# First-tile transpose split over two PSUM banks, with a second completion semaphore, in a raw-Bass macaron block (FFN, attention, FFN)

A Trainium2 kernel in raw Bass, reviewed for correctness before it was run.

## The reference

~~~python
import numpy as np
import jax
import jax.numpy as jnp
def _softmax(x, axis=-1):
    return jax.nn.softmax(x, axis=axis)
def _gelu(x):
    return jax.nn.gelu(x, approximate=True)
def _silu(x):
    return jax.nn.silu(x)
def _sigmoid(x):
    return jax.nn.sigmoid(x)
def _layernorm(x, axis=-1, eps=1e-05):
    m = jnp.mean(x, axis=axis, keepdims=True)
    v = jnp.var(x, axis=axis, keepdims=True)
    return (x - m) / jnp.sqrt(v + eps)
def _scatter_add(tgt, idx, src, axis=0):
    return tgt.at[idx].add(src)
def _segment_sum(src, seg, n):
    return jax.ops.segment_sum(src, seg, n)
kernel_name = 'mk_macaron_d1_jaxref_r8_9c7f76'
def setup_inputs(seed: int=0):
    np.random.seed(seed)
    _w = jnp.asarray
    def _L0_attn_setup():
        import jax, jax.numpy as jnp
        import numpy as np
        D = 128
        B = 4
        S = 512
        LN_EPS = 1e-05
        def _layer_norm(x, gamma, beta):
            mu = jnp.mean(x, axis=-1, keepdims=True)
            var = jnp.mean(jnp.square(x - mu), axis=-1, keepdims=True)
            return (x - mu) * jax.lax.rsqrt(var + LN_EPS) * gamma + beta
        key = jax.random.key(seed)
        ks = jax.random.split(key, 5)
        scale = 1.0 / np.sqrt(D)
        return {'hidden_states': jax.random.normal(ks[0], (B, S, D), dtype=jnp.float32), 'attention_mask': jnp.ones((B, S), dtype=jnp.int32), 'Wk': jax.random.normal(ks[1], (D, D), dtype=jnp.float32) * scale, 'bk': jnp.zeros((D,), dtype=jnp.float32), 'Wka': jax.random.normal(ks[2], (D, D), dtype=jnp.float32) * scale, 'bka': jnp.zeros((D,), dtype=jnp.float32), 'Wv': jax.random.normal(ks[3], (D, D), dtype=jnp.float32) * scale, 'bv': jnp.zeros((D,), dtype=jnp.float32), 'gamma': jnp.ones((D,), dtype=jnp.float32), 'beta': jnp.zeros((D,), dtype=jnp.float32)}
    _L0_attn_in = _L0_attn_setup()
    def _L0_ffn_setup():
        import jax, jax.numpy as jnp
        import numpy as np
        D_IN, D_HID = (128, 512)
        def _ternary(key, shape):
            return jax.random.randint(key, shape, -1, 2).astype(jnp.float32)
        def _tlin(x, w, s):
            return jnp.einsum('bsi,oi->bso', x, w) * s
        key = jax.random.key(seed)
        ks = jax.random.split(key, 12)
        inv = lambda fan: 1.0 / np.sqrt(fan).astype(np.float32)
        return {'x': jax.random.normal(ks[0], (4, 256, D_IN), dtype=jnp.float32), 'w1_w': _ternary(ks[1], (D_HID, D_IN)), 'w1_s': jax.random.uniform(ks[2], (D_HID,), dtype=jnp.float32) * inv(D_IN), 'w2_w': _ternary(ks[3], (D_HID, D_IN)), 'w2_s': jax.random.uniform(ks[4], (D_HID,), dtype=jnp.float32) * inv(D_IN), 'h1_w': _ternary(ks[5], (D_HID, D_HID)), 'h1_s': jax.random.uniform(ks[6], (D_HID,), dtype=jnp.float32) * inv(D_HID), 'h2_w': _ternary(ks[7], (D_HID, D_HID)), 'h2_s': jax.random.uniform(ks[8], (D_HID,), dtype=jnp.float32) * inv(D_HID), 'w3_w': _ternary(ks[9], (D_IN, D_HID)), 'w3_s': jax.random.uniform(ks[10], (D_IN,), dtype=jnp.float32) * inv(D_HID)}
    _L0_ffn_in = _L0_ffn_setup()
    _d = {'L0_attn_hidden_states': _L0_attn_in['hidden_states'], 'L0_attn_attention_mask': _L0_attn_in['attention_mask'], 'L0_attn_Wk': _L0_attn_in['Wk'], 'L0_attn_bk': _L0_attn_in['bk'], 'L0_attn_Wka': _L0_attn_in['Wka'], 'L0_attn_bka': _L0_attn_in['bka'], 'L0_attn_Wv': _L0_attn_in['Wv'], 'L0_attn_bv': _L0_attn_in['bv'], 'L0_attn_gamma': _L0_attn_in['gamma'], 'L0_attn_beta': _L0_attn_in['beta'], 'L0_ffn_w1_w': _L0_ffn_in['w1_w'], 'L0_ffn_w1_s': _L0_ffn_in['w1_s'], 'L0_ffn_w2_w': _L0_ffn_in['w2_w'], 'L0_ffn_w2_s': _L0_ffn_in['w2_s'], 'L0_ffn_h1_w': _L0_ffn_in['h1_w'], 'L0_ffn_h1_s': _L0_ffn_in['h1_s'], 'L0_ffn_h2_w': _L0_ffn_in['h2_w'], 'L0_ffn_h2_s': _L0_ffn_in['h2_s'], 'L0_ffn_w3_w': _L0_ffn_in['w3_w'], 'L0_ffn_w3_s': _L0_ffn_in['w3_s']}
    _x0 = _d['L0_attn_hidden_states']
    _d['L0_attn_hidden_states'] = jax.random.normal(jax.random.fold_in(jax.random.key(seed), 1), (16, 256, 128), dtype=_x0.dtype)
    del _x0
    return _d
def reference(L0_attn_hidden_states, L0_attn_attention_mask, L0_attn_Wk, L0_attn_bk, L0_attn_Wka, L0_attn_bka, L0_attn_Wv, L0_attn_bv, L0_attn_gamma, L0_attn_beta, L0_ffn_w1_w, L0_ffn_w1_s, L0_ffn_w2_w, L0_ffn_w2_s, L0_ffn_h1_w, L0_ffn_h1_s, L0_ffn_h2_w, L0_ffn_h2_s, L0_ffn_w3_w, L0_ffn_w3_s):
    def _L0_attn_ref(hidden_states, attention_mask, Wk, bk, Wka, bka, Wv, bv, gamma, beta):
        import jax, jax.numpy as jnp
        import numpy as np
        D = 128
        B = 4
        S = 512
        LN_EPS = 1e-05
        def _layer_norm(x, gamma, beta):
            mu = jnp.mean(x, axis=-1, keepdims=True)
            var = jnp.mean(jnp.square(x - mu), axis=-1, keepdims=True)
            return (x - mu) * jax.lax.rsqrt(var + LN_EPS) * gamma + beta
        h = _layer_norm(hidden_states, gamma, beta)
        d_model = h.shape[-1]
        keys = jnp.einsum('bsd,ed->bse', h, Wk) + bk
        values = jnp.einsum('bsd,ed->bse', h, Wv) + bv
        key_att = jnp.einsum('bsd,ed->bse', keys, Wka) + bka
        keys_weight = jnp.exp(key_att / jnp.sqrt(jnp.asarray(d_model, h.dtype)))
        keys_weight = keys_weight / jnp.cumsum(keys_weight, axis=1)
        pooled_keys = jnp.cumsum(keys_weight * keys, axis=1)
        return pooled_keys * values
    def _L0_ffn_ref(x, w1_w, w1_s, w2_w, w2_s, h1_w, h1_s, h2_w, h2_s, w3_w, w3_s):
        import jax, jax.numpy as jnp
        import numpy as np
        D_IN, D_HID = (128, 512)
        def _ternary(key, shape):
            return jax.random.randint(key, shape, -1, 2).astype(jnp.float32)
        def _tlin(x, w, s):
            return jnp.einsum('bsi,oi->bso', x, w) * s
        h = jax.nn.silu(_tlin(x, w1_w, w1_s)) * _tlin(x, w2_w, w2_s)
        h = jax.nn.gelu(_tlin(h, h1_w, h1_s), approximate=False)
        h = jax.nn.gelu(_tlin(h, h2_w, h2_s), approximate=False)
        return _tlin(h, w3_w, w3_s)
    x = L0_attn_hidden_states
    x = x + 0.5 * _L0_ffn_ref(_layernorm(x, axis=-1), L0_ffn_w1_w, L0_ffn_w1_s, L0_ffn_w2_w, L0_ffn_w2_s, L0_ffn_h1_w, L0_ffn_h1_s, L0_ffn_h2_w, L0_ffn_h2_s, L0_ffn_w3_w, L0_ffn_w3_s)
    x = x + _L0_attn_ref(_layernorm(x, axis=-1), L0_attn_attention_mask, L0_attn_Wk, L0_attn_bk, L0_attn_Wka, L0_attn_bka, L0_attn_Wv, L0_attn_bv, L0_attn_gamma, L0_attn_beta)
    x = x + 0.5 * _L0_ffn_ref(_layernorm(x, axis=-1), L0_ffn_w1_w, L0_ffn_w1_s, L0_ffn_w2_w, L0_ffn_w2_s, L0_ffn_h1_w, L0_ffn_h1_s, L0_ffn_h2_w, L0_ffn_h2_s, L0_ffn_w3_w, L0_ffn_w3_s)
    return x
_drawn_inputs = setup_inputs
def setup_inputs(seed=0):
    import zlib
    import numpy as np
    out = dict(_drawn_inputs(seed))
    spreads = {'L0_attn_bk': (0.0, 0.1),
     'L0_attn_bka': (0.0, 0.1),
     'L0_attn_bv': (0.0, 0.1),
     'L0_attn_gamma': (1.0, 0.2),
     'L0_attn_beta': (0.0, 0.1)}
    factors = {}
    for name, (base, spread) in spreads.items():
        noise = np.random.default_rng([zlib.crc32(name.encode()), seed]).standard_normal(out[name].shape)
        drawn = base * np.exp(spread * noise) if base else spread * noise
        out[name] = jnp.asarray(drawn.astype(out[name].dtype))
    for name, factor in factors.items():
        out[name] = (out[name] * factor).astype(out[name].dtype)
    return out
~~~

## The kernel before

This version failed with a data race:

~~~text
PsumBankConflict: PSUM bank conflict (core 0): Activation READ(xt_ps) and the earlier DVE READ(xt_ps) both use PSUM bank 7, partitions 0-31, and nothing orders them: the earlier instruction is DVE instruction #17 and engine Activation is only synchronized with DVE instructions through #15. Two engines may not access one 2048-byte PSUM bank within the same 32-partition quadrant at the same time, reads included and whether or not their bytes overlap (here partitions 0-127 on DVE and 0-127 on Activation): the bank is one single-ported RAM per partition and the hardware does not arbitrate. On trn2 the NEFF runs to completion and NRT reports TRAINIUM_NC_ERROR_TYPE_PSUM_COLLISION (NRT_EXEC_COMPLETED_WITH_ERR, code 1004), a colliding read can return corrupted data and a colliding Activation or DVE write is mostly dropped; measured for every pairing of a PE write, an Activation read or write and a DVE read or write in one block, clean across quadrants and across banks. Order the two with a semaphore wait, or put them on different banks. (neuron-cc's scheduler fences such pairs, in a pass concourse does not run; Tile serializes the accesses to each PSUM bank.)
Prior Instruction I-3054 : DVE TensorCopy wait:S[s_t]>=1 out=[dt.float32@xn_first_set+256:[[512, 128], [1, 256]]] in=[dt.float32@xt_ps_set+256:[[512, 128], [1, 256]]]  update:S[s_xlo]++1
[cut]
~~~

~~~python
from contextlib import ExitStack
import concourse.bass as bass
from concourse import mybir
P = 128
F32 = mybir.dt.float32
F32R = mybir.dt.float32r
I32 = mybir.dt.int32
U16 = mybir.dt.uint16
ALU = mybir.AluOpType
ACT = mybir.ActivationFunctionType
AX_X = mybir.AxisListType.X
TOK = 512
SUB = TOK // P
ACT_Z = 2
EPS = 1e-5
WARM_UP = 10
VEC = {"s1": (0, 4), "s2": (4, 4), "sh1": (8, 4), "sh2": (12, 4), "s3": (16, 1),
       "gamma": (17, 1), "beta": (18, 1), "bk": (19, 1), "bka": (20, 1), "bv": (21, 1)}
NVEC = 22
START = {
    "PE": (
        "",
        "t p1.0 p1.1 p1.2 p1.3 flag:sum",
    ),
    "ACT": (
        "zwait z",
        "t hi:h1.0 hi:h1.1 tanh.0 bits:h2.0 tanh.1 high1.0 bits:h2.1 tanh.2 high1.1 bits:w3 tanh.3 high1.2 high1.3",
    ),
    "DVE": (
        "stats aggr veps scales bits:w1 norm",
        "bits:w2 t bits:h1.0 bits:h1.1 bits:h1.2 gate.0 bits:h1.3 up.0 gate.1 up.1 bits:h2.2 bits:h2.3 "
        "flag:raise gate.2 flag:copy up.2 gate.3 up.3 low1.3 stats aggr veps",
    ),
}
FIRST_STEP = {
    "PE": "p2a.0 p2a.1 p2b.0 p2b.1 p2.2 p2.3 t p1.0 p1.1 p3.0 p1.2 p3.1 p1.3 p3.2 p3.3",
    "ACT": "gelu2.0 high2.0 gelu2.1 high2.1 1:zwait 1:z gelu2.2 high2.2 t gelu2.3 tanh.0 high2.3 tanh.1 high1.0 "
           "gelu3.0 high1.1 tanh.2 high3.0 gelu3.1 tanh.3 high1.2 high3.1 high1.3 zwait gelu3.2 z high3.2 gelu3.3 "
           "high3.3",
    "DVE": "low2.0 1:norm low2.1 low2.2 t low2.3 gate.0 up.0 gate.1 up.1 low1.0 low1.1 gate.2 up.2 low3.0 gate.3 "
           "up.3 stats low1.2 low3.1 aggr low1.3 veps low3.2 norm low3.3",
}
ORDER = {
    "PE": (
        "p2.0 p2.1 t p2.2 p1.0 p1.1 p2.3 a:t p1.2 p4 p1.3 a:keys p3.0 p3.1 dt a:logits p3.2 p3.3",
        "t p2.0 p2.1 p1.0 p1.1 p4 p2.2 a:values p2.3 b:t dt p1.2 p1.3 a:dt p3.0 b:keys p3.1 p3.2 p3.3 "
        "b:logits",
        "p4 p2.0 p2.1 t p2.2 p1.0 dt b:values p1.1 p2.3 p1.2 b:dt p3.0 p1.3 p3.1 p3.2 p3.3",
        "p2.0 p2.1 t p2.2 p1.0 p2.3 p1.1 p1.2 p4 p3.0 p3.1 p1.3 p3.2 dt p3.3",
    ),
    "ACT": (
        "gelu2.0 t high2.0 gelu2.1 high2.1 a:zwait gelu2.2 tanh.0 a:z high2.2 tanh.1 gelu2.3 a:t tanh.2 "
        "high1.0 zwait high2.3 high1.1 z tanh.3 high1.2 p4 a:keys gelu3.0 high1.3 high3.0 gelu3.1 a:logits "
        "high3.1 gelu3.2 gelu3.3 high3.2 high3.3",
        "t b:zwait gelu2.0 gelu2.1 b:z high2.0 tanh.0 high2.1 gelu2.2 p4 tanh.1 high2.2 gelu2.3 high1.0 b:t "
        "high1.1 high2.3 tanh.2 tanh.3 b:keys gelu3.0 high1.2 gelu3.1 high3.0 high3.1 high1.3 gelu3.2 "
        "high3.2 zwait gelu3.3 high3.3 b:logits z",
        "gelu2.0 p4 high2.0 gelu2.1 t high2.1 tanh.0 gelu2.2 high2.2 tanh.1 gelu2.3 high1.0 high2.3 high1.1 "
        "tanh.2 gelu3.0 high3.0 tanh.3 gelu3.1 high3.1 high1.2 gelu3.2 high3.2 high1.3 gelu3.3 zwait "
        "high3.3 z",
        "gelu2.0 t gelu2.1 high2.0 high2.1 tanh.0 gelu2.2 high2.2 gelu2.3 high2.3 tanh.1 tanh.2 high1.0 "
        "gelu3.0 zwait high1.1 p4 high3.0 gelu3.1 tanh.3 high1.2 high3.1 gelu3.2 high1.3 high3.2 gelu3.3 z "
        "high3.3",
    ),
    "DVE": (
        "a:stats a:aggr a:veps t low2.0 a:norm stats low2.1 gate.0 up.0 aggr veps gate.1 low2.2 up.1 gate.2 "
        "low1.0 up.2 low2.3 low1.1 gate.3 up.3 low1.2 norm dt low3.0 low1.3 b:stats a:cumsum b:aggr b:veps "
        "low3.1 a:recip.0 low3.2 low3.3",
        "t a:recip.1 a:weight b:norm gate.0 low2.0 a:weight_keys up.0 low2.1 a:pool a:values gate.1 low2.2 "
        "up.1 dt low1.0 low1.1 low2.3 gate.2 up.2 gate.3 a:dt stats up.3 aggr veps low3.0 low3.1 low3.2 "
        "norm low1.2 low3.3 low1.3 b:cumsum b:recip.0",
        "b:recip.1 low2.0 t b:weight low2.1 b:weight_keys gate.0 b:pool dt up.0 gate.1 b:values low2.2 up.1 "
        "low2.3 low1.0 b:dt gate.2 stats up.2 gate.3 low3.0 low1.1 aggr up.3 veps low3.1 low1.2 low1.3 norm "
        "low3.2 low3.3",
        "stats t low2.0 aggr low2.1 gate.0 veps up.0 low2.2 low2.3 gate.1 norm up.1 low1.0 low1.1 gate.2 "
        "up.2 low3.0 gate.3 up.3 low1.2 low3.1 low1.3 dt low3.2 low3.3",
    ),
}
POOL_FIRST = 3
AHEAD = {"stats": 2, "aggr": 2, "veps": 2, "norm": 2, "zwait": 2, "z": 2, "t": 1, "p1": 1, "tanh": 1, "gate": 1,
         "up": 1, "high1": 1, "low1": 1, "p4": -1, "dt": -1}
def macaron_block(nc, x, w1t, w2t, h1t, h2t, w3t, wkt, wkat, wvt, vecs, out, seq):
    D = wkt.shape[0]
    ntok = x.shape[1] // D * P
    HID = w1t.shape[1]
    MC = HID // P
    NT = ntok // TOK
    NB = ntok // P
    SCALE = float(D) ** -0.5
    assert D == P and TOK % seq == 0
    with ExitStack() as ctx:
        def sb(name, shape, dt=F32):
            return ctx.enter_context(nc.sbuf_tensor(name, shape, dt))
        def bank(name):
            return ctx.enter_context(nc.psum_tensor(name, [P, TOK], F32))
        def sem(name):
            return ctx.enter_context(nc.semaphore(name))
        x_sb = sb("x_sb", [P, 2 * NB * D])
        vec = sb("vec", [P, NVEC])
        names = {"w1": (1, HID), "w2": (1, HID), "h1": (MC, HID), "h2": (MC, HID), "w3": (MC, D)}
        raw = {n: sb(f"raw_{n}", [P, k * m]) for n, (k, m) in names.items()}
        whi = {n: sb(f"hi_{n}", [P, k * m], F32R) for n, (k, m) in names.items()}
        wk = sb("wk", [P, D])
        wka = sb("wka", [P, D])
        wv = sb("wv", [P, D])
        ident = sb("ident", [P, P])
        ones = sb("ones", [P, seq])
        half = sb("half", [P, SUB])
        s1_half = sb("s1_half", [P, MC])
        s12_half = sb("s12_half", [P, MC])
        s3_half = sb("s3_half", [P, 1])
        bka_s = sb("bka_s", [P, 1])
        parts = [(n, k) for n in ("w1", "w2", "h1", "h2", "w3") for k in range(MC if n[0] == "h" else 1)]
        bits = sb("bits", [P, len(parts)])
        seen = sb("seen", [P, HID])
        inexact = sb("inexact", [P, 1])
        flag_i = sb("flag_i", [P, 1], I32)
        stats = sb("stats", [P, SUB, 6])
        mv = sb("mv", [P, SUB, 2])
        veps = sb("veps", [P, SUB])
        fence = sb("fence", [P, 1])
        primed = sb("primed", [P, 1])
        neg_mean = sb("neg_mean", [P, SUB])
        rstd = sb("rstd", [P, SUB])
        nmr = sb("nmr", [P, SUB])
        z = sb("z", [P, TOK])
        xn_first = sb("xn_first", [P, TOK])
        xn_hi = sb("xn_hi", [P, TOK], F32R)
        xn_lo = sb("xn_lo", [P, TOK], F32R)
        tanh_b = [sb(f"tanh_{i}", [P, TOK]) for i in range(2)]
        gate_b = [sb(f"gate_{i}", [P, TOK]) for i in range(2)]
        full1 = [sb(f"full1_{i}", [P, TOK]) for i in range(2)]
        full23 = [sb(f"full23_{i}", [P, TOK]) for i in range(2)]
        act_hi = {n: sb(f"act{n}_hi", [P, MC, TOK], F32R) for n in (1, 2, 3)}
        act_lo = {n: sb(f"act{n}_lo", [P, MC, TOK], F32R) for n in (1, 2, 3)}
        delta = sb("delta", [P, TOK])
        adelta = sb("adelta", [P, TOK])
        h_t = sb("h_t", [P, TOK])
        keys = sb("keys", [P, TOK])
        kw = sb("kw", [P, TOK])
        csum = sb("csum", [P, TOK])
        rcsum = sb("rcsum", [P, TOK])
        wgt = sb("wgt", [P, TOK])
        wgt_keys = sb("wgt_keys", [P, TOK])
        pooled = sb("pooled", [P, TOK])
        gate_ps = [bank(f"gate_ps{i}") for i in range(2)]
        up_ps = [bank(f"up_ps{i}") for i in range(2)]
        hid_ps = [bank(f"hid_ps{i}") for i in range(2)]
        y_ps = bank("y_ps")
        xt_ps = bank("xt_ps")
        s_x0, s_x1t, s_xr, s_vec, s_w1, s_w2, s_w3, s_watt, s_out = (
            sem(n) for n in ("s_x0", "s_x1t", "s_xr", "s_vec", "s_w1", "s_w2", "s_w3", "s_watt", "s_out"))
        s_h1 = [sem(f"s_h1_{k}") for k in range(MC)]
        s_h2 = [sem(f"s_h2_{k}") for k in range(MC)]
        s_const = sem("s_const")
        s_small = sem("s_small")
        s_whi = {n: sem(f"s_whi_{n}") for n in names}
        s_bits = sem("s_bits")
        s_inexact = sem("s_inexact")
        s_bn, s_mv, s_ve, s_pow, s_z, s_t = (sem(n) for n in ("s_bn", "s_mv", "s_ve", "s_pow", "s_z", "s_t"))
        s_nmr, s_za = sem("s_nmr"), sem("s_za")
        s_xhi, s_xlo = sem("s_xhi"), sem("s_xlo")
        s_fps = sem("s_fps")
        s_flag = sem("s_flag")
        s_p1, s_tanh, s_gate, s_full1 = (sem(n) for n in ("s_p1", "s_tanh", "s_gate", "s_full1"))
        s_p = {n: sem(f"s_p{n}") for n in (2, 3)}
        s_gelu = {n: sem(f"s_gelu{n}") for n in (2, 3)}
        s_hi = {n: sem(f"s_hi{n}") for n in (1, 2, 3)}
        s_lo = {n: sem(f"s_lo{n}") for n in (1, 2, 3)}
        s_p4, s_delta, s_dt, s_x1 = (sem(n) for n in ("s_p4", "s_delta", "s_dt", "s_x1"))
        s_ht, s_key, s_keysb, s_att, s_kw, s_val = (
            sem(n) for n in ("s_ht", "s_key", "s_keysb", "s_att", "s_kw", "s_val"))
        s_cs, s_rc, s_wg, s_wgk, s_pool, s_adelta, s_at, s_x2 = (
            sem(n) for n in ("s_cs", "s_rc", "s_wg", "s_wgk", "s_pool", "s_adelta", "s_at", "s_x2"))
        def act_z(t):
            return 1 if isinstance(t, int) and t == 0 else ACT_Z
        def loaded(n, k):
            return {"w1": s_w1, "w2": s_w2, "w3": s_w3, "h1": s_h1[k], "h2": s_h2[k]}[n]
        def part(of, n, k):
            return of[n][:, k * HID:(k + 1) * HID]
        def col(name, m=0):
            return vec[:, VEC[name][0] + m:VEC[name][0] + m + 1]
        def wblk(parts, name, k, m):
            n = names[name][1]
            return parts[name][:, k * n + m * P:k * n + (m + 1) * P]
        def xblk(t, j):
            return x_sb[:, bass.ds(t * TOK + j * P, P)]
        def gate_home(T, m):
            return y_ps if isinstance(T, int) and (T, m) == (0, 2) else gate_ps[m % 2]
        def up_home(T, m):
            return hid_ps[1] if isinstance(T, int) and (T, m) == (0, 2) else up_ps[m % 2]
        def low_halves(n, k):
            return part(raw, n, k).bitcast(U16).rearrange("p (c two) -> p c two", two=2)[:, :, 0]
        block = ctx.enter_context(nc.Block())
        @block.sync
        def _(eng):
            def xload(t0, t1, s):
                eng.dma_start(x_sb[:, t0 * TOK:t1 * TOK], x[:, t0 * TOK:t1 * TOK]).then_inc(s, 16)
            xload(0, 1, s_x0)
            eng.dma_start(raw["w2"][:, :], w2t).then_inc(s_w2, 16)
            for k in (0, 2):
                eng.dma_start(part(raw, "h1", k), h1t[:, k * HID:(k + 1) * HID]).then_inc(s_h1[k], 16)
            xload(1, 2, s_x1t)
            for k in range(MC):
                eng.dma_start(part(raw, "h2", k), h2t[:, k * HID:(k + 1) * HID]).then_inc(s_h2[k], 16)
            eng.dma_start(raw["w3"][:, :], w3t).then_inc(s_w3, 16)
            eng.wait_ge(s_h2[MC - 1], 16)
            eng.wait_ge(s_w3, 16)
            xload(2, NT, s_xr)
            for dst, src in ((wk, wkt), (wka, wkat), (wv, wvt)):
                eng.dma_start(dst[:, :], src).then_inc(s_watt, 16)
            with eng.Fori(0, NT) as t:
                eng.wait_ge(s_x1, t + (NT + 1))
                eng.dma_start(out[:, bass.ds(t * TOK, TOK)],
                              x_sb[:, bass.ds(t * TOK + NT * TOK, TOK)]).then_inc(s_out, 16)
            eng.wait_ge(s_out, 16 * NT)
        @block.gpsimd
        def _(eng):
            for s in (s_adelta, s_x2, s_wgk, s_za):
                eng.sem_inc(s, 1)
            eng.memset(ident[:, :], 0.0).then_inc(s_const, 1)
            eng.memset(ones[:, :], 1.0).then_inc(s_const, 1)
            eng.memset(half[:, :], -0.5).then_inc(s_const, 1)
            eng.wait_ge(s_const, 3)
            eng.affine_select(out=ident[:, :], in_=ident[:, :], compare_op=ALU.not_equal, fill=1.0,
                              base=0, pattern=[[-1, P]], channel_multiplier=1).then_inc(s_const, 1)
            def norm(n):
                eng.wait_ge(s_ve, n + 1)
                eng.wait_ge(s_za, n + 1)
                eng.tensor_tensor(rstd[:, :], veps[:, :], half[:, :], ALU.pow).then_inc(s_pow, 1)
                eng.wait_ge(s_pow, n + 1)
                eng.tensor_tensor(nmr[:, :], neg_mean[:, :], rstd[:, :], ALU.mult).then_inc(s_nmr, 1)
            def hi(n, k):
                eng.wait_ge(loaded(n, k), 16)
                eng.tensor_copy(part(whi, n, k), part(raw, n, k)).then_inc(s_whi[n], 1)
            def low1(m):
                eng.wait_ge(s_hi[1], m + 1)
                eng.tensor_tensor(act_lo[1][:, m, :], full1[m % 2][:, :], act_hi[1][:, m, :].bitcast(F32),
                                  ALU.subtract).then_inc(s_lo[1], 1)
            norm(0)
            hi("h1", 2)
            hi("h1", 3)
            hi("w1", 0)
            hi("w2", 0)
            hi("h2", 0)
            for m in range(POOL_FIRST):
                low1(m)
                hi("h2", m + 1)
            norm(1)
            hi("w3", 0)
            with eng.Fori(2, 3 * NT) as n:
                norm(n)
        GROUP, ATT = 3, 2
        FIRST = 2
        LOOPS = NT // ATT
        assert FIRST + GROUP * LOOPS + 2 == 2 * NT
        def schedule(engine, emit, start):
            def step(i, order, L):
                for item in order.split():
                    which, _, stage = item.rpartition(":")
                    stage, _, chunk = stage.partition(".")
                    chunk = int(chunk) if chunk else None
                    if which in ("hi", "bits", "flag"):
                        emit(which, chunk, stage, L)
                    elif which.isdigit():
                        emit(stage, chunk, int(which), L)
                    elif which and L is not None:
                        emit("att_" + stage, chunk, ATT * L + "ab".index(which), L)
                    elif not which:
                        t = i + AHEAD.get(stage, 0)
                        if not isinstance(t, int) or 0 <= t < 2 * NT:
                            emit(stage, chunk, t, L)
            eng, orders = {"PE": nc.tensor, "ACT": nc.scalar, "DVE": nc.vector}[engine], ORDER[engine]
            if start:
                step(-2, START[engine][0], None)
                step(-1, START[engine][1], None)
                return
            step(0, FIRST_STEP[engine], None)
            for i in range(1, FIRST):
                step(i, orders[GROUP], None)
            with eng.Fori(0, LOOPS) as L:
                for s in range(GROUP):
                    step(GROUP * L + (FIRST + s), orders[s], L)
            for i in range(2 * NT - 2, 2 * NT + 1):
                step(i, orders[GROUP], None)
        class Uses:
            def __init__(self, start, per_loop):
                self.n, self.per_loop, self.loop_base = start, per_loop, None
            def peek(self, L):
                if L is not None and self.loop_base is None:
                    self.loop_base = self.n
                if L is None and self.loop_base is not None:
                    assert self.n == self.loop_base + self.per_loop
                    self.n, self.loop_base = self.n + (LOOPS - 1) * self.per_loop, None
                return self.n if L is None else L * self.per_loop + self.n
            def next(self, L):
                n = self.peek(L)
                self.n += 1
                return n
        @block.tensor
        def _(eng):
            def products(ps, blocks, done, general, first=True, last=True):
                seq_ = []
                for name, k, m, hi, lo in blocks:
                    for a, ready in (hi, lo):
                        if general:
                            seq_.append((wblk(raw, name, k, m), a.bitcast(F32), ready))
                        else:
                            seq_.append((wblk(whi, name, k, m), a, ready))
                for n, (w, a, ready) in enumerate(seq_):
                    if ready is not None:
                        eng.wait_ge(*ready)
                    mm = eng.matmul(ps, w, a, start=(first and n == 0), stop=(last and n == len(seq_) - 1))
                if done is not None:
                    mm.then_inc(done, 1)
            def layer(n, T, k, wait):
                c = MC * T + k + 1
                return ((act_hi[n][:, k, :], (s_hi[n], c) if wait else None),
                        (act_lo[n][:, k, :], (s_lo[n], c) if wait else None))
            def transpose4(dst, src, done):
                for j in range(SUB):
                    mm = eng.transpose(dst[:, j * P:(j + 1) * P], src[:, j * P:(j + 1) * P], ident[:, :])
                mm.then_inc(done, 1)
            def p1(T, m, general):
                c = MC * T + m
                if isinstance(T, int) and T == 1 and m == 0:
                    eng.wait_ge(s_whi["w1"], 1)
                    eng.wait_ge(s_whi["w2"], 1)
                if isinstance(T, int) and (T, m) == (1, 0):
                    eng.wait_ge(s_full1, 1)
                else:
                    eng.wait_ge(s_full1, c - 1)
                hi, lo = (xn_hi[:, :], (s_xhi, T + 1)), (xn_lo[:, :], (s_xlo, T + 1))
                if m > 0:
                    hi, lo = (hi[0], None), (lo[0], None)
                products(gate_ps[m % 2][:, :], [("w1", 0, m, hi, lo)], None, general)
                products(up_ps[m % 2][:, :], [("w2", 0, m, (hi[0], None), (lo[0], None))], s_p1, general)
            def p1_first(m):
                if m == 0:
                    eng.wait_ge(s_w1, 16)
                    eng.wait_ge(s_w2, 16)
                    eng.wait_ge(s_xhi, 1)
                    eng.wait_ge(s_xlo, 1)
                if m == 3:
                    eng.wait_ge(s_full1, 2)
                eng.matmul(gate_home(0, m)[:, :], wblk(raw, "w1", 0, m), xn_first[:, :], start=True, stop=True)
                eng.matmul(up_home(0, m)[:, :], wblk(raw, "w2", 0, m), xn_first[:, :], start=True,
                           stop=True).then_inc(s_p1, 1)
            def p23(n, T, m, general, ks=range(MC)):
                prev, w = (1, "h1") if n == 2 else (2, "h2")
                first, last = ks[0] == 0, ks[-1] == MC - 1
                if isinstance(T, int) and T == 0 and m == 0 and first:
                    eng.wait_ge(s_whi[w], MC)
                if isinstance(T, int) and (n, T, m) == (2, 0, 1) and first:
                    eng.wait_ge(s_full1, 3)
                if not first:
                    pass
                elif n == 2 and m < 2:
                    if not (isinstance(T, int) and T == 0):
                        eng.wait_ge(s_gelu[3], MC * T - MC + m + 3)
                elif n == 3 and m < 2:
                    eng.wait_ge(s_gelu[2], MC * T + m + 3)
                else:
                    eng.wait_ge(s_gelu[n], MC * T + m - 1)
                products(hid_ps[m % 2][:, :], [(w, k, m, *layer(prev, T, k, wait=(m == 0))) for k in ks],
                         s_p[n] if last else None, general, first, last)
            def flag_sum():
                eng.wait_ge(s_inexact, 1)
                eng.matmul(hid_ps[0][0:1, 0:1], inexact[:, 0:1], ones[:, 0:1], start=True, stop=True).then_inc(s_fps, 1)
            def stages(general, transposed, xt_reader):
                norms = Uses(transposed, GROUP + ATT)
                last = {"xt": xt_reader, "y": [(s_gate, 3)], "inside": False}
                def free(bank, reader):
                    for s, n in last[bank]:
                        eng.wait_ge(s, n)
                    last[bank] = [reader]
                def emit(stage, chunk, t, L):
                    if L is not None and not last["inside"]:
                        last.update(xt=[(s_xlo, GROUP * L + FIRST), (s_adelta, ATT * L + 1)],
                                    y=[(s_x1, GROUP * L + (FIRST - 1)), (s_x2, ATT * L + 1)], inside=True)
                    if L is None and last["inside"]:
                        last.update(xt=[(s_xlo, 2 * NT - 1), (s_adelta, NT + 1)],
                                    y=[(s_x1, 2 * NT - 3), (s_x2, NT + 1)], inside=False)
                    if stage == "flag":
                        flag_sum()
                    elif stage == "p1" and isinstance(t, int) and t == 0:
                        p1_first(chunk)
                    elif stage == "p1":
                        p1(t, chunk, general)
                    elif stage in ("p2a", "p2b"):
                        p23(2, t, chunk, general, range(0, 2) if stage == "p2a" else range(2, MC))
                    elif stage in ("p2", "p3"):
                        p23(int(stage[1]), t, chunk, general)
                    elif stage in ("t", "att_t"):
                        n = norms.next(L)
                        eng.wait_ge(s_z, n + 1)
                        eng.wait_ge(s_za, n + 2)
                        free("xt", (s_xlo if stage == "t" else s_ht, t + 1))
                        transpose4(xt_ps, z, s_t)
                    elif stage == "p4":
                        if isinstance(t, int) and t == 0:
                            eng.wait_ge(s_whi["w3"], 1)
                        free("y", (s_delta, t + 1))
                        products(y_ps[:, :], [("w3", k, 0, *layer(3, t, k, wait=True)) for k in range(MC)],
                                 s_p4, general)
                    elif stage == "dt":
                        free("y", (s_x1, t + 1))
                        transpose4(y_ps, delta, s_dt)
                    elif stage == "att_keys":
                        free("xt", (s_keysb, t + 1))
                        eng.wait_ge(s_watt, 48)
                        eng.matmul(xt_ps[:, :], wk[:, :], h_t[:, :], start=True, stop=True).then_inc(s_key, 1)
                    elif stage == "att_logits":
                        free("xt", (s_kw, t + 1))
                        eng.matmul(xt_ps[:, :], wka[:, :], keys[:, :], start=True, stop=True).then_inc(s_att, 1)
                    elif stage == "att_values":
                        free("xt", (s_adelta, t + 2))
                        eng.matmul(xt_ps[:, :], wv[:, :], h_t[:, :], start=True, stop=True).then_inc(s_val, 1)
                    elif stage == "att_dt":
                        eng.wait_ge(s_adelta, t + 2)
                        free("y", (s_x2, t + 2))
                        transpose4(y_ps, adelta, s_at)
                return emit
            eng.wait_ge(s_const, 4)
            for _ in range(WARM_UP):
                eng.matmul(y_ps[0:1, 0:seq], ones[:, 0:1], ones[:, :], start=True, stop=True)
            schedule("PE", stages(False, 0, []), True)
            with eng.register("flag") as flag:
                eng.wait_ge(s_flag, 1)
                eng.reg_load(flag, flag_i[0:1, 0:1])
                with eng.If_eq(flag, 0):
                    schedule("PE", stages(False, 1, [(s_xhi, 1), (s_xlo, 1)]), False)
                with eng.Else():
                    schedule("PE", stages(True, 1, [(s_xhi, 1), (s_xlo, 1)]), False)
        @block.scalar
        def _(eng):
            eng.dma_start(raw["w1"][:, :], w1t).then_inc(s_w1, 16)
            eng.dma_start(vec[:, :], vecs).then_inc(s_vec, 16)
            for k in (1, 3):
                eng.dma_start(part(raw, "h1", k), h1t[:, k * HID:(k + 1) * HID]).then_inc(s_h1[k], 16)
            eng.wait_ge(s_const, 3)
            eng.activation(primed[:, :], half[:, 0:1], ACT.Gelu)
            def hi(n, k):
                eng.wait_ge(loaded(n, k), 16)
                eng.activation(part(whi, n, k), part(raw, n, k), ACT.Copy).then_inc(s_whi[n], 1)
            def tanh(T, m):
                c = MC * T + m
                if isinstance(T, int) and c == 0:
                    eng.wait_ge(s_small, 4)
                eng.wait_ge(s_p1, c + 1)
                if not (isinstance(T, int) and c < 2):
                    eng.wait_ge(s_gate, c - 1)
                eng.activation(tanh_b[m % 2][:, :], gate_home(T, m)[:, :], ACT.Tanh,
                               scale=s1_half[:, m:m + 1]).then_inc(s_tanh, 1)
            def high1(T, m):
                eng.wait_ge(s_full1, MC * T + m + 1)
                eng.activation(act_hi[1][:, m, :], full1[m % 2][:, :], ACT.Copy).then_inc(s_hi[1], 1)
            def gelu(n, T, m):
                eng.wait_ge(s_p[n], MC * T + m + 1)
                if n == 2 and m < 2:
                    if not (isinstance(T, int) and T == 0):
                        eng.wait_ge(s_lo[3], MC * T - MC + m + 3)
                elif n == 3 and m < 2:
                    eng.wait_ge(s_lo[2], MC * T + m + 3)
                else:
                    eng.wait_ge(s_lo[n], MC * T + m - 1)
                eng.activation(full23[m % 2][:, :], hid_ps[m % 2][:, :], ACT.Gelu,
                               scale=col("sh1" if n == 2 else "sh2", m)).then_inc(s_gelu[n], 1)
            def high23(n, T, m):
                eng.wait_ge(s_gelu[n], MC * T + m + 1)
                eng.activation(act_hi[n][:, m, :], full23[m % 2][:, :], ACT.Copy).then_inc(s_hi[n], 1)
            def or_bits(n, k):
                eng.wait_ge(loaded(n, k), 16)
                q = parts.index((n, k))
                eng.activation(seen[:, :], low_halves(n, k), ACT.Copy, accum_out=bits[:, q:q + 1]).then_inc(s_bits, 1)
            def z_blocks(t):
                for j in range(act_z(t)):
                    zz = eng.activation(z[:, j * P:(j + 1) * P], xblk(t, j), ACT.Identity, bias=nmr[:, j:j + 1],
                                        scale=rstd[:, j:j + 1])
                zz.then_inc(s_za, 1)
            norms, z_norms = Uses(0, GROUP + ATT), Uses(0, GROUP + ATT)
            def emit(stage, chunk, t, L):
                if stage == "hi":
                    hi(t, chunk or 0)
                elif stage == "bits":
                    or_bits(t, chunk or 0)
                elif stage == "tanh":
                    tanh(t, chunk)
                elif stage == "high1":
                    high1(t, chunk)
                elif stage in ("zwait", "att_zwait"):
                    n = z_norms.next(L)
                    eng.wait_ge(s_nmr, n + 1)
                    if not isinstance(n, int) or n > 0:
                        eng.wait_ge(s_t, n)
                elif stage in ("z", "att_z"):
                    z_blocks(t)
                elif stage in ("gelu2", "gelu3"):
                    gelu(int(stage[-1]), t, chunk)
                elif stage in ("high2", "high3"):
                    high23(int(stage[-1]), t, chunk)
                elif stage == "p4":
                    eng.wait_ge(s_p4, t + 1)
                    eng.activation(delta[:, :], y_ps[:, :], ACT.Copy, scale=s3_half[:, 0:1]).then_inc(s_delta, 1)
                elif stage == "t":
                    eng.wait_ge(s_t, norms.next(L) + 1)
                    if isinstance(t, int) and t == 0:
                        eng.activation(xn_first[:, 0:TOK // 2], xt_ps[:, 0:TOK // 2], ACT.Copy).then_inc(s_xhi, 1)
                    else:
                        eng.activation(xn_hi[:, :], xt_ps[:, :], ACT.Copy).then_inc(s_xhi, 1)
                elif stage == "att_t":
                    eng.wait_ge(s_t, norms.next(L) + 1)
                    eng.activation(h_t[:, :], xt_ps[:, :], ACT.Identity, bias=col("beta"),
                                   scale=col("gamma")).then_inc(s_ht, 1)
                elif stage == "att_keys":
                    eng.wait_ge(s_key, t + 1)
                    eng.wait_ge(s_wgk, t + 1)
                    eng.activation(keys[:, :], xt_ps[:, :], ACT.Identity, bias=col("bk")).then_inc(s_keysb, 1)
                elif stage == "att_logits":
                    eng.wait_ge(s_att, t + 1)
                    eng.activation(kw[:, :], xt_ps[:, :], ACT.Exp, bias=bka_s[:, 0:1],
                                   scale=SCALE).then_inc(s_kw, 1)
            schedule("ACT", emit, True)
            schedule("ACT", emit, False)
        @block.vector
        def _(eng):
            def scales():
                eng.wait_ge(s_vec, 16)
                eng.tensor_scalar(s1_half[:, :], vec[:, 0:MC], 0.5, None, ALU.mult).then_inc(s_small, 1)
                eng.tensor_scalar(s3_half[:, :], col("s3"), 0.5, None, ALU.mult).then_inc(s_small, 1)
                eng.tensor_scalar(bka_s[:, :], col("bka"), SCALE, None, ALU.mult).then_inc(s_small, 1)
                eng.wait_ge(s_small, 3)
                eng.tensor_tensor(s12_half[:, :], s1_half[:, :], vec[:, 4:4 + MC], ALU.mult).then_inc(s_small, 1)
            def or_bits(n, k):
                eng.wait_ge(loaded(n, k), 16)
                q = parts.index((n, k))
                eng.tensor_reduce(bits[:, q:q + 1], low_halves(n, k), AX_X, ALU.max).then_inc(s_bits, 1)
            def raise_flag():
                eng.wait_ge(s_bits, len(parts))
                eng.tensor_reduce(inexact[:, :], bits[:, :], AX_X, ALU.max).then_inc(s_inexact, 1)
            def copy_flag():
                eng.wait_ge(s_fps, 1)
                eng.tensor_copy(flag_i[0:1, :], hid_ps[0][0:1, 0:1]).then_inc(s_flag, 1)
            def norm_stats(t):
                for j in range(SUB):
                    eng.bn_stats(stats[:, j, :], xblk(t, j)).then_inc(s_bn, 1)
            def norm_aggr(n):
                eng.wait_ge(s_bn, SUB * n + SUB)
                eng.memset(fence[:, :], 0.0)
                for j in range(SUB):
                    eng.bn_aggr(mv[:, j, :], stats[:, j, :]).then_inc(s_mv, 1)
            def norm_veps(n, a, b):
                eng.wait_ge(s_mv, SUB * n + SUB)
                eng.tensor_scalar(neg_mean[:, :], mv[:, :, 0], -1.0, None, ALU.mult)
                eng.tensor_scalar(veps[:, :], mv[:, :, 1], a, b, ALU.mult, ALU.add).then_inc(s_ve, 1)
            def norm_apply(n, t):
                if isinstance(n, int) and n == 0:
                    eng.wait_ge(s_pow, 1)
                else:
                    eng.wait_ge(s_nmr, n + 1)
                    eng.wait_ge(s_t, n)
                for j in range(act_z(t), SUB):
                    zz = eng.tensor_scalar(z[:, j * P:(j + 1) * P], xblk(t, j), mv[:, j, 0:1], rstd[:, j:j + 1],
                                           ALU.subtract, ALU.mult)
                zz.then_inc(s_z, 1)
            def gate(T, m):
                c = MC * T + m
                eng.wait_ge(s_tanh, c + 1)
                if not (isinstance(T, int) and c < 2):
                    eng.wait_ge(s_full1, c - 1)
                eng.scalar_tensor_tensor(gate_b[m % 2][:, :], tanh_b[m % 2][:, :], 1.0, gate_home(T, m)[:, :],
                                         ALU.add, ALU.mult).then_inc(s_gate, 1)
            def up(T, m):
                c = MC * T + m
                eng.wait_ge(s_gate, c + 1)
                if not (isinstance(T, int) and c < 2):
                    eng.wait_ge(s_lo[1], c - 1)
                eng.scalar_tensor_tensor(full1[m % 2][:, :], up_home(T, m)[:, :], s12_half[:, m:m + 1],
                                         gate_b[m % 2][:, :], ALU.mult, ALU.mult).then_inc(s_full1, 1)
            def low(n, T, m):
                eng.wait_ge(s_hi[n], MC * T + m + 1)
                if n == 1 and isinstance(T, int) and T == 0:
                    eng.wait_ge(s_lo[1], POOL_FIRST)
                full = full1 if n == 1 else full23
                eng.tensor_tensor(act_lo[n][:, m, :], full[m % 2][:, :], act_hi[n][:, m, :].bitcast(F32),
                                  ALU.subtract).then_inc(s_lo[n], 1)
            def batches():
                return [slice(b * seq, (b + 1) * seq) for b in range(TOK // seq)]
            norms = {stage: Uses(0, GROUP + ATT) for stage in ("aggr", "veps", "norm")}
            x2_adds = Uses(0, ATT)
            def emit(stage, chunk, t, L):
                if stage == "bits":
                    or_bits(t, chunk or 0)
                elif stage == "flag":
                    (raise_flag if t == "raise" else copy_flag)()
                elif stage == "scales":
                    scales()
                elif stage == "stats":
                    if L is None and t == 0:
                        eng.wait_ge(s_x0, 16)
                    elif L is None and t == 1:
                        eng.wait_ge(s_x1t, 16)
                    elif L is None and t == 2:
                        eng.wait_ge(s_xr, 16)
                    elif L is not None:
                        eng.wait_ge(s_x2, x2_adds.peek(L) + 1)
                    elif t >= NT:
                        eng.wait_ge(s_x2, NT + 1)
                    norm_stats(t)
                elif stage == "att_stats":
                    eng.wait_ge(s_x1, t + 1)
                    norm_stats(t)
                elif stage in ("aggr", "att_aggr"):
                    norm_aggr(norms["aggr"].next(L))
                elif stage == "veps":
                    norm_veps(norms["veps"].next(L), 1.0, EPS)
                elif stage == "att_veps":
                    norm_veps(norms["veps"].next(L), 1.0 + EPS, EPS * EPS)
                elif stage in ("norm", "att_norm"):
                    norm_apply(norms["norm"].next(L), t)
                elif stage == "t" and isinstance(t, int) and t == 0:
                    eng.wait_ge(s_t, 1)
                    eng.tensor_copy(xn_first[:, TOK // 2:], xt_ps[:, TOK // 2:]).then_inc(s_xlo, 1)
                elif stage == "t":
                    eng.wait_ge(s_xhi, t + 1)
                    eng.tensor_tensor(xn_lo[:, :], xt_ps[:, :], xn_hi[:, :].bitcast(F32),
                                      ALU.subtract).then_inc(s_xlo, 1)
                elif stage == "gate":
                    gate(t, chunk)
                elif stage == "up":
                    up(t, chunk)
                elif stage in ("low1", "low2", "low3"):
                    low(int(stage[-1]), t, chunk)
                elif stage == "dt":
                    eng.wait_ge(s_dt, t + 1)
                    xt = x_sb[:, bass.ds(t * TOK, TOK)]
                    eng.tensor_tensor(xt, xt, y_ps[:, :], ALU.add).then_inc(s_x1, 1)
                elif stage == "att_cumsum":
                    eng.wait_ge(s_kw, t + 1)
                    for b in batches():
                        cs = eng.tensor_tensor_scan(csum[:, b], ones[:, :], kw[:, b], 0.0, ALU.mult, ALU.add)
                    cs.then_inc(s_cs, 1)
                elif stage == "att_recip":
                    eng.wait_ge(s_cs, t + 1)
                    b = batches()[chunk]
                    eng.reciprocal(rcsum[:, b], csum[:, b]).then_inc(s_rc, 1)
                elif stage == "att_weight":
                    eng.wait_ge(s_rc, (t + 1) * (TOK // seq))
                    eng.tensor_tensor(wgt[:, :], kw[:, :], rcsum[:, :], ALU.mult).then_inc(s_wg, 1)
                elif stage == "att_weight_keys":
                    eng.wait_ge(s_wg, t + 1)
                    eng.tensor_tensor(wgt_keys[:, :], wgt[:, :], keys[:, :], ALU.mult).then_inc(s_wgk, 1)
                elif stage == "att_pool":
                    eng.wait_ge(s_wgk, t + 2)
                    for b in batches():
                        pl = eng.tensor_tensor_scan(pooled[:, b], ones[:, :], wgt_keys[:, b], 0.0,
                                                    ALU.mult, ALU.add)
                    pl.then_inc(s_pool, 1)
                elif stage == "att_values":
                    eng.wait_ge(s_pool, t + 1)
                    eng.wait_ge(s_x2, t + 1)
                    eng.wait_ge(s_val, t + 1)
                    eng.scalar_tensor_tensor(adelta[:, :], xt_ps[:, :], col("bv"), pooled[:, :],
                                             ALU.add, ALU.mult).then_inc(s_adelta, 1)
                elif stage == "att_dt":
                    x2_adds.next(L)
                    eng.wait_ge(s_at, t + 1)
                    eng.tensor_tensor(x_sb[:, bass.ds(t * TOK + NT * TOK, TOK)], x_sb[:, bass.ds(t * TOK, TOK)],
                                      y_ps[:, :], ALU.add).then_inc(s_x2, 1)
            schedule("DVE", emit, True)
            schedule("DVE", emit, False)
def kernel(**inputs):
    import numpy as _np
    import concourse.bacc as _bacc
    from concourse import mybir as _mybir
    from concourse.bass_utils import run_bass_kernel_spmd as _run
    def get(n):
        return _np.asarray(inputs[n])
    X = get("L0_attn_hidden_states")
    nb, seq, D = X.shape
    def blocks(a):
        return _np.ascontiguousarray(a.reshape(-1, P, a.shape[1]).transpose(1, 0, 2).reshape(P, -1))
    arrays = {"x": blocks(X.reshape(nb * seq, D))}
    for n, src in (("w1t", "L0_ffn_w1_w"), ("w2t", "L0_ffn_w2_w"), ("h1t", "L0_ffn_h1_w"), ("h2t", "L0_ffn_h2_w"),
                   ("w3t", "L0_ffn_w3_w"), ("wkt", "L0_attn_Wk"), ("wkat", "L0_attn_Wka"), ("wvt", "L0_attn_Wv")):
        arrays[n] = blocks(get(src).T)
    cols = [get(f"L0_ffn_{n}_s").reshape(-1, P).T for n in ("w1", "w2", "h1", "h2", "w3")]
    cols += [get(f"L0_attn_{n}").reshape(1, P).T for n in ("gamma", "beta", "bk", "bka", "bv")]
    arrays["vecs"] = _np.ascontiguousarray(_np.concatenate(cols, axis=1))
    nc = _bacc.Bacc("TRN2", target_bir_lowering=False, num_devices=1)
    args = [nc.dram_tensor(n, a.shape, _mybir.dt.from_np(a.dtype), kind="ExternalInput").ap()
            for n, a in arrays.items()]
    out = nc.dram_tensor("out", arrays["x"].shape, F32, kind="ExternalOutput").ap()
    macaron_block(nc, *args, out, seq)
    r = _run(nc, [arrays], core_ids=[0])
    return r.results[0]["out"].reshape(P, -1, D).transpose(1, 0, 2).reshape(nb, seq, D)
~~~

## The change

For token tile 0 the normalised activations are transposed on TensorE and copied to `xn_first` by ScalarE and VectorE in parallel, half each. The two halves now land in different PSUM banks: blocks 0 and 1 go to `xt_ps` and signal `s_t`, and blocks 2 and 3 go to `y_ps` and signal a new semaphore, `s_t_half`. ScalarE copies from `xt_ps` and VectorE from `y_ps`, so the two copies can overlap without sharing a bank. All later tiles keep the single four-block transpose into `xt_ps`.

~~~diff
--- before.py
+++ after.py
@@ -157,9 +157,9 @@
         s_whi = {n: sem(f"s_whi_{n}") for n in names}
         s_bits = sem("s_bits")
         s_inexact = sem("s_inexact")
         s_bn, s_mv, s_ve, s_pow, s_z, s_t = (sem(n) for n in ("s_bn", "s_mv", "s_ve", "s_pow", "s_z", "s_t"))
-        s_nmr, s_za = sem("s_nmr"), sem("s_za")
+        s_nmr, s_za, s_t_half = sem("s_nmr"), sem("s_za"), sem("s_t_half")
         s_xhi, s_xlo = sem("s_xhi"), sem("s_xlo")
         s_fps = sem("s_fps")
         s_flag = sem("s_flag")
         s_p1, s_tanh, s_gate, s_full1 = (sem(n) for n in ("s_p1", "s_tanh", "s_gate", "s_full1"))
@@ -316,10 +316,10 @@
             def layer(n, T, k, wait):
                 c = MC * T + k + 1
                 return ((act_hi[n][:, k, :], (s_hi[n], c) if wait else None),
                         (act_lo[n][:, k, :], (s_lo[n], c) if wait else None))
-            def transpose4(dst, src, done):
-                for j in range(SUB):
+            def transpose4(dst, src, done, js=range(SUB)):
+                for j in js:
                     mm = eng.transpose(dst[:, j * P:(j + 1) * P], src[:, j * P:(j + 1) * P], ident[:, :])
                 mm.then_inc(done, 1)
             def p1(T, m, general):
                 c = MC * T + m
@@ -395,9 +395,13 @@
                         n = norms.next(L)
                         eng.wait_ge(s_z, n + 1)
                         eng.wait_ge(s_za, n + 2)
                         free("xt", (s_xlo if stage == "t" else s_ht, t + 1))
-                        transpose4(xt_ps, z, s_t)
+                        if isinstance(t, int) and t == 0:
+                            transpose4(xt_ps, z, s_t, range(0, SUB // 2))
+                            transpose4(y_ps, z, s_t_half, range(SUB // 2, SUB))
+                        else:
+                            transpose4(xt_ps, z, s_t)
                     elif stage == "p4":
                         if isinstance(t, int) and t == 0:
                             eng.wait_ge(s_whi["w3"], 1)
                         free("y", (s_delta, t + 1))
@@ -618,10 +622,10 @@
                     norm_veps(norms["veps"].next(L), 1.0 + EPS, EPS * EPS)
                 elif stage in ("norm", "att_norm"):
                     norm_apply(norms["norm"].next(L), t)
                 elif stage == "t" and isinstance(t, int) and t == 0:
-                    eng.wait_ge(s_t, 1)
-                    eng.tensor_copy(xn_first[:, TOK // 2:], xt_ps[:, TOK // 2:]).then_inc(s_xlo, 1)
+                    eng.wait_ge(s_t_half, 1)
+                    eng.tensor_copy(xn_first[:, TOK // 2:], y_ps[:, TOK // 2:]).then_inc(s_xlo, 1)
                 elif stage == "t":
                     eng.wait_ge(s_xhi, t + 1)
                     eng.tensor_tensor(xn_lo[:, :], xt_ps[:, :], xn_hi[:, :].bitcast(F32),
                                       ALU.subtract).then_inc(s_xlo, 1)
~~~

## The check

The check is the build for the chip, then a run in the instruction-level simulator with its race detector on. The run must end, and the outputs must be finite and agree with the reference within bounds. The ways it can end:

A. it passes
B. a data race: two accesses to the same memory (SBUF, PSUM or DRAM) that nothing orders, a PSUM bank conflict among them
C. a semaphore race: a wait that different increments can meet, or an increment or clear that is not ordered with a wait and can change what the wait sees
D. deadlock or hang: instructions wait on each other for ever, whether the build finds the cycle, the simulator stops, or the run times out
E. NaN or inf turns up in an output or on the way
F. wrong values: finite, but they differ from the reference by more than the check allows
G. a read of memory that was never written or still holds another tile's data, or an access out of bounds
H. the build refuses the kernel: no space, an operand or instruction that the hardware rules do not allow, or a check of the builder such as low-precision accumulation
I. the chip stops the program with an error

## The review, before the run

**The earlier conflict.** At tile 0 ScalarE reads `xt_ps[:, 0:TOK // 2]` after `s_t` >= 1. VectorE now reads `y_ps[:, TOK // 2:]` after `s_t_half` >= 1. The Trainium skill's PSUM page makes the rule per bank and quadrant, reads against reads included. Each of the eight [128, 512] fp32 tensors fills one bank, so these reads no longer meet.

**Columns.** `transpose4(y_ps, z, s_t_half, range(SUB // 2, SUB))` writes j = 2 and 3, columns 256 to 511, on all partitions. VectorE reads exactly those. ScalarE reads columns 0 to 255 of `xt_ps`, written by j = 0 and 1. Nothing unwritten is read, and the writes into `xn_first` are disjoint.

**`y_ps`, the new tenant (least trusted place).**
- Before: only the warm-up matmuls write it, on the same in-order TensorE.
- After: `p1_first(2)` writes it through `gate_home(0, 2)`. `p1_first(0)` already waited for `s_xhi` >= 1 and `s_xlo` >= 1, and `s_xlo` is incremented by VectorE's copy out of `y_ps`. The overwrite therefore follows the read.
- ScalarE's `tanh.2` reads it after `s_p1` >= 3, and VectorE's `gate.2` after `s_tanh` >= 3. Both chain back through TensorE to `s_xlo`.
- The first `p4` then frees it with `"y": [(s_gate, 3)]`, which covers `gate(0, 2)`.

**`z` reuse.** `s_t` now fires when only blocks 0 and 1 are transposed, so every wait of `s_t` >= 1 needs checking.
- ScalarE's `1:zwait` waits for `s_t` >= 1, then writes z blocks 0 and 1 (`act_z(1)` = 2). Those are the blocks already consumed.
- VectorE's `1:norm` writes blocks 2 and 3. Its `s_t` >= 1 wait alone would not cover them, but its stage `t` for tile 0 earlier passed `s_t_half` >= 1.

**Dropped VectorE wait on `s_t`.** Tile 1's `veps` overwrites `neg_mean`, which Pool's `norm(0)` reads. The order still holds: `s_nmr`, ScalarE z, `s_za` >= 2 on TensorE, the transposes, `s_t_half`, VectorE.

**`xt_ps` afterwards.** The tile 1 transpose in either branch starts from `[(s_xhi, 1), (s_xlo, 1)]`, so it waits for ScalarE's read. For tiles >= 1 VectorE waits for `s_xhi` >= t + 1 before reading the same bank, so those reads are serial. At loop entry the listed `s_xlo` >= 3L + 2 is one low. TensorE's preceding `p1` already waited for 3L + 3.

**Counts.** `s_t` still gets one increment per transpose: 24 in all (16 + 8), matching Pool's `norm` 0 to 23. `s_t_half` has one increment and one wait. `isinstance(t, int) and t == 0` is true only in START, because attention trips carry a loop expression.

**Deadlock in START.** TensorE needs `s_z` 1 and `s_za` 2, neither of which depends on the new semaphore. The transposes then issue without further waits, and both copies release `p1.0`. `flag:raise` needs 11 `s_bits`: 8 from VectorE and 3 from ScalarE. ScalarE's last, `bits:w3`, needs only `up.1` before it, which precedes `flag:raise`.

**The rest, not reached by the earlier failing run.**
- `hid_ps[1]` lent to `up(0, 2)`: `p2a.1` waits for `s_full1` >= 3. Safe.
- `hid_ps[0]` flag cell: TensorE waits for `s_flag` before reusing the bank. Safe.
- `act_hi[1]` overwrite while `p2.3` reads it: every ScalarE order has `gelu2.3` before `high1.0`. Safe.
- `act_hi[3]` against `p4`: ScalarE's `p4` precedes `high3.0` in every order. Safe.
- Loop-exit values: with NT = 8, LOOPS = 4 and 2 + 12 + 2 = 16. The `s_x1` 13 and `s_xlo` 15 entries match.
- Final rows: the output DMA waits for `s_x1` >= t + 9.

**Numerics.** fp32 transposes and copies leave the values unchanged whichever bank holds them. The double layernorm term `1.0 + EPS, EPS * EPS` and the tanh form of silu are algebraically right.

Every suspicion about the change closes on a wait. What remains is some untested interaction later in the schedule.

A 0.92, B 0.03, C 0.01, D 0.01, E 0.003, F 0.015, G 0.005, H 0.005, I 0.002

Forecast: A.

## The result

The version deadlocked.

~~~text
DeadlockException: Deadlock detected!
simulate(): machine quiescent with 31 timeline(s) still parked — deadlock:
  core 0 I-119: parked on SemWait { wait: SyncWait { sync_type: semaphore, id: 147, ant_name: Some("s_hi1"), wait_mode: sem_ge_imm, wait_value: Some(1), wait_reg: None }, receive_overhead_ns: 35 }
  core 0 I-121: parked on DeviceAcquire { device: Engine { engine: Pool, component: WAIT_STAGE }, role: OTHER, parts: DeviceParts { mask: 65535, mode: 0 } }
  core 0 I-123: parked on DeviceAcquire { device: Engine { engine: Pool, component: WAIT_STAGE }, role: OTHER, parts: DeviceParts { mask: 65535, mode: 0 } }
  core 0 I-125: parked on DeviceAcquire { device: Engine { engine: Pool, component: WAIT_STAGE }, role: OTHER, parts: DeviceParts { mask: 65535, mode: 0 } }
  core 0 I-127: parked on DeviceAcquire { device: Engine { engine: Pool, component: WAIT_STAGE }, role: OTHER, parts: DeviceParts { mask: 65535, mode: 0 } }
  core 0 I-129: parked on DeviceAcquire { device: Engine { engine: Pool, component: WAIT_STAGE }, role: OTHER, parts: DeviceParts { mask: 65535, mode: 0 } }
  core 0 I-131: parked on DeviceAcquire { device: Engine { engine: Pool, component: WAIT_STAGE }, role: OTHER, parts: DeviceParts { mask: 65535, mode: 0 } }
  core 0 I-181: parked on DeviceAcquire { device: Engine { engine: PE, component: WAIT_STAGE }, role: OTHER, parts: DeviceParts { mask: 65535, mode: 0 } }
  core 0 I-181: parked on SemWait { wait: SyncWait { sync_type: semaphore, id: 142, ant_name: Some("s_full1"), wait_mode: sem_ge_imm, wait_value: Some(2), wait_reg: None }, receive_overhead_ns: 29 }
  core 0 I-182: parked on DeviceAcquire { device: Engine { engine: PE, component: WAIT_STAGE }, role: OTHER, parts: DeviceParts { mask: 65535, mode: 0 } }
  core 0 I-184: parked on DeviceAcquire { device: Engine { engine: PE, component: WAIT_STAGE }, role: OTHER, parts: DeviceParts { mask: 65535, mode: 0 } }
  core 0 I-186: parked on DeviceAcquire { device: Engine { engine: PE, component: WAIT_STAGE }, role: OTHER, parts: DeviceParts { mask: 65535, mode: 0 } }
  core 0 I-2388: parked on SemWait { wait: SyncWait { sync_type: semaphore, id: 118, ant_name: Some("s_small"), wait_mode: sem_ge_imm, wait_value: Some(4), wait_reg: None }, receive_overhead_ns: 4 }
  core 0 I-3062: parked on SemWait { wait: SyncWait { sync_type: semaphore, id: 140, ant_name: Some("s_tanh"), wait_mode: sem_ge_imm, wait_value: Some(1), wait_reg: None }, receive_overhead_ns: 7 }
[cut]
~~~

## The repair

A later version passed the same check. Against the failing version:

~~~diff
--- before.py
+++ after.py
@@ -27,7 +27,7 @@
         "t hi:h1.0 hi:h1.1 tanh.0 bits:h2.0 tanh.1 high1.0 bits:h2.1 tanh.2 high1.1 bits:w3 tanh.3 high1.2 high1.3",
     ),
     "DVE": (
-        "stats aggr veps scales bits:w1 norm",
+        "stats aggr veps vec:scales bits:w1 norm",
         "bits:w2 t bits:h1.0 bits:h1.1 bits:h1.2 gate.0 bits:h1.3 up.0 gate.1 up.1 bits:h2.2 bits:h2.3 "
         "flag:raise gate.2 flag:copy up.2 gate.3 up.3 low1.3 stats aggr veps",
     ),
@@ -112,7 +112,7 @@
         bka_s = sb("bka_s", [P, 1])
         parts = [(n, k) for n in ("w1", "w2", "h1", "h2", "w3") for k in range(MC if n[0] == "h" else 1)]
         bits = sb("bits", [P, len(parts)])
-        seen = sb("seen", [P, HID])
+        seen = {(n, k): sb(f"seen_{n}_{k}", [P, HID]) for n, k in (("h2", 0), ("h2", 1), ("w3", 0))}
         inexact = sb("inexact", [P, 1])
         flag_i = sb("flag_i", [P, 1], I32)
         stats = sb("stats", [P, SUB, 6])
@@ -260,7 +260,7 @@
                     which, _, stage = item.rpartition(":")
                     stage, _, chunk = stage.partition(".")
                     chunk = int(chunk) if chunk else None
-                    if which in ("hi", "bits", "flag"):
+                    if which in ("hi", "bits", "flag", "vec"):
                         emit(which, chunk, stage, L)
                     elif which.isdigit():
                         emit(stage, chunk, int(which), L)
@@ -476,7 +476,7 @@
             def or_bits(n, k):
                 eng.wait_ge(loaded(n, k), 16)
                 q = parts.index((n, k))
-                eng.activation(seen[:, :], low_halves(n, k), ACT.Copy, accum_out=bits[:, q:q + 1]).then_inc(s_bits, 1)
+                eng.activation(seen[n, k][:, :], low_halves(n, k), ACT.Copy, accum_out=bits[:, q:q + 1]).then_inc(s_bits, 1)
             def z_blocks(t):
                 for j in range(act_z(t)):
                     zz = eng.activation(z[:, j * P:(j + 1) * P], xblk(t, j), ACT.Identity, bias=nmr[:, j:j + 1],
@@ -597,7 +597,7 @@
                     or_bits(t, chunk or 0)
                 elif stage == "flag":
                     (raise_flag if t == "raise" else copy_flag)()
-                elif stage == "scales":
+                elif stage == "vec":
                     scales()
                 elif stage == "stats":
                     if L is None and t == 0:
~~~

## Which parts matter

Each of these was run through the same check:

- only the part of the repair at lines 479 to 479 (from `eng.activation(seen[:, :], low_halves(n, k), ACT.Copy, accum_out=bits[`) of the failing version: was refused by the build ("ValueError: Slice must be None, int, slice, DynSlice, or RuntimeValue /   line 276, in schedule: step(-1, START[engine][1], None) /   line 264, in step: emit(which, chunk, stage, L)")
- the repair without its part at lines 115 to 115 (from `seen = sb("seen", [P, HID])`) of the failing version: was refused by the build ("ValueError: Slice must be None, int, slice, DynSlice, or RuntimeValue /   line 276, in schedule: step(-1, START[engine][1], None) /   line 264, in step: emit(which, chunk, stage, L)")
- only the part of the repair at lines 30 to 30 (from `"stats aggr veps scales bits:w1 norm",`) of the failing version: deadlocked, as before
- only the part of the repair at lines 263 to 263 (from `if which in ("hi", "bits", "flag"):`) of the failing version: deadlocked, as before
- only the part of the repair at lines 600 to 600 (from `elif stage == "scales":`) of the failing version: deadlocked, as before
- the repair without its part at lines 30 to 30 (from `"stats aggr veps scales bits:w1 norm",`) of the failing version: deadlocked, as before

## Why

The fault is an instruction group that is never emitted. `"stats aggr veps scales bits:w1 norm"` is VectorE's first START string, run by `step(-2, START[engine][0], None)`. `scales` has no prefix, so `step` takes its last branch:

- `t = i + AHEAD.get(stage, 0)`
- `if not isinstance(t, int) or 0 <= t < 2 * NT:`

`stats`, `aggr`, `veps` and `norm` have `AHEAD` 2 and get t = 0. `bits:w1` goes through the prefix branch. `scales` is not in `AHEAD`, so t = -2 + 0 = -2, and the item is dropped without an error.

Only `scales()` increments `s_small`: three `tensor_scalar` and one `tensor_tensor`, four in all. `s_small` therefore stays at 0.

The waiter comes later on another engine. ScalarE's second START string runs `t hi:h1.0 hi:h1.1 tanh.0`, and `tanh(0, 0)` holds `eng.wait_ge(s_small, 4)`. This is not a cycle: the instructions that should satisfy the wait do not exist.

The rest of the message follows:

- I-2388 is that wait, `s_small` >= 4.
- I-3062 waits for `s_tanh` >= 1. That is `gate(0, 0)`, with c + 1 = 1, behind `tanh.0`.
- I-181 waits for `s_full1` >= 2. That is `p1_first(3)`; `up.0` and `up.1` stand behind `gate.0` on VectorE.
- I-119 waits for `s_hi1` >= 1. That is Pool's `low1(0)`; `high1.0` stands behind `tanh.0` on ScalarE.
- The entries on `WAIT_STAGE` shown are I-181 itself and later Pool and PE instructions queued behind those.

The change under review is not involved. TensorE stands at `p1_first(3)`, so it passed the waits of `p1_first(0)` on `s_xhi` and `s_xlo`. Both tile 0 copies had finished, and the bank conflict was not reported. The version before has the same `scales` token and the same filter. It was stopped earlier, at the tile 0 reads.

Three lines of the repair cure the deadlock together, and none silences a check:

- Line 30 gives the item a prefix, `vec:scales`.
- Line 263 adds `"vec"` to the prefixes that bypass the range test, giving `emit("vec", None, "scales", None)`.
- Line 600 matches the `"vec"` that now arrives as `stage`.

The four increments then exist, and so do the scale columns that `tanh`, `up`, `p4` and `att_logits` read. The runs agree: each of the three alone still deadlocks, and the repair without line 30 still deadlocks. From the code, line 30 alone falls through every branch of `step`, because `which` is non-empty and `L` is `None`. Line 263 alone leaves the token unprefixed, and line 600 alone is never reached with `"vec"`. The repair without line 263, or without line 600, is not run.

The two `seen` edits (lines 115 and 479) have nothing to do with the deadlock. They give each of ScalarE's three `or_bits` calls its own scratch buffer. All three calls come after `tanh.0`, so the failing run never reached them. They depend on each other: line 479 alone, and the repair without line 115, are refused by the build, since the single `seen` tensor cannot be indexed by a name and a number.

The evidence does not settle whether the check would object to the shared `seen`, which three ScalarE instructions write with no wait of theirs on each other. Of the repair, lines 30, 263 and 600 are what this deadlock calls for. They were not run without the `seen` edits and may then meet a further complaint. From the code, a `"scales": 2` entry in `AHEAD` would also get the item emitted (not run).

## On a chip

Yes: the four increments are missing from the program itself, so ScalarE would wait for `s_small` >= 4 for ever and the execute would time out. This rests on the code and on the Trainium skill's hang-debugging page, which names an unsatisfiable semaphore wait as a kernel-level cause of hangs. No chip run is shown.

## The review in hindsight

The review traced the changed banks well: the parked state shows that tile 0's copies completed, and the repaired version, which keeps those banks, passed. It missed the fault in the paragraph "Deadlock in START". That paragraph checked `s_z`, `s_za` and `s_bits`, then said "ScalarE's last, `bits:w3`, needs only `up.1` before it".

That assumes `tanh.0` can run. Its wait `eng.wait_ge(s_small, 4)` was never listed, and neither was the producer of `s_small`. Nothing in the review shows each START item passed through `step`.

Reading `scales` through that function shows the fault: no prefix, no `AHEAD` entry, i = -2, so t = -2 fails `0 <= t < 2 * NT`. The "Counts" paragraph counted the increments of `s_t` and `s_t_half` only.

The closing line, "Every suspicion about the change closes on a wait", speaks of the diff. The paragraph on the rest did look beyond it, at bank and buffer reuse, loop-exit values and the output rows, but not at whether `s_small` has a producer. The earlier run had stopped at tile 0's copies, before `tanh.0`, so everything from the first `tanh` on was unproven. The review did put "untested interaction later in the schedule" as the remaining risk, but gave D only 0.01.

## What to carry to other kernels

When a schedule is written as strings and a driver decides which items to emit, pass every item through the driver's filter with its real index, and look for items that are dropped without an error. For each semaphore, count the increments that are actually emitted against the highest wait, including semaphores the change does not touch. If the previous version stopped early, treat everything after that point as unproven; here the stuck wait stood a few ScalarE instructions beyond the repaired conflict, and its producer was already missing before the change.
